# A change to a kernel

A Trainium2 kernel in Tile. Each change is traced through the code before it is run; then its result is given, and at the end why.

## The inputs

From the reference program:

~~~python
kernel_name = 'mk_conv_attn_hybrid_d4_conv_nchw256_a631f3'
~~~

The reference program's inputs, by name, type and shape:

~~~text
x: float32 [2, 256, 32, 32]
L0_conv_Wq: float32 [256, 256]
L0_conv_bq: float32 [256]
L0_conv_Wk: float32 [256, 256]
L0_conv_bk: float32 [256]
L0_conv_Wv: float32 [256, 256]
L0_conv_bv: float32 [256]
L0_conv_Wo: float32 [256, 256]
L0_conv_bo: float32 [256]
L1_conv_gn_w: float32 [256]
L1_conv_gn_b: float32 [256]
L1_conv_w_in: float32 [1536, 256]
L1_conv_w_out: float32 [256, 512]
L1_conv_b_out: float32 [256]
L2_attn_w_qkv: float32 [768, 256]
L2_attn_b_qkv: float32 [768]
L2_attn_rel_pos: float32 [8, 127]
L2_attn_w_out: float32 [256, 256]
L2_attn_b_out: float32 [256]
L2_ffn_Wr: float32 [256, 8]
L2_ffn_br: float32 [8]
L2_ffn_ln_g: float32 [8, 256]
L2_ffn_ln_b: float32 [8, 256]
L2_ffn_W1: float32 [8, 256, 1024]
L2_ffn_b1: float32 [8, 1024]
L2_ffn_W2: float32 [8, 1024, 256]
L2_ffn_b2: float32 [8, 256]
L3_attn_Wt: float32 [256, 32]
L3_attn_Wx: float32 [256, 32]
L3_attn_bh: float32 [32]
L3_attn_Wa: float32 [32, 1]
L3_attn_ba: float32 [1]
L3_ffn_gate_w: float32 [256, 8]
L3_ffn_gate_b: float32 [8]
L3_ffn_W1: float32 [8, 256, 512]
L3_ffn_b1: float32 [8, 512]
L3_ffn_W2: float32 [8, 512, 256]
L3_ffn_b2: float32 [8, 256]
~~~

## The kernel

This version passes the check below. Parts that the changes do not touch are left out, as marked.

~~~python
from contextlib import ExitStack
import numpy as np
import concourse.bacc as bacc
import concourse.bass as bass
import concourse.tile as tile
from concourse import mybir
from concourse._compat import with_exitstack
from concourse.ap import dram_disjoint_views
from concourse.bass_utils import run_bass_kernel_spmd
from concourse.masks import make_identity
F32 = mybir.dt.float32
BF16 = mybir.dt.bfloat16
# ... lines 13 to 18 left out
P = 128
B, C, N = 2, 256, 1024
T = B * N
NT = T // P
CC = C // P
CH = 512
# ... lines 25 to 28 left out
E = 8
# ... lines 30 to 35 left out
def drain(steps):
    while True:
        try:
            next(steps)
        except StopIteration as end:
            return end.value
class Steps:
    def __init__(self, steps):
        self.steps, self.done, self.value = steps, False, None
    def step(self):
        try:
            next(self.steps)
        except StopIteration as end:
            if not self.done:
                self.done, self.value = True, end.value
    def drain(self):
        while not self.done:
            self.step()
def broadcast(ap, shape):
    return ap.unsqueeze(len(shape) - 1).to_broadcast(shape)
class Stack:
# ... lines 57 to 82 left out
    def rsqrt(self, var, eps):
# ... lines 84 to 91 left out
        for _ in range(3):
# ... lines 93 to 134 left out
    def attention(self, chunks, pools):
        nc = self.nc
        p_t, p_o, p_r, sb = pools
# ... lines 138 to 141 left out
        def score(n):
# ... lines 143 to 145 left out
            for half in range(2):
                part = slice(64 * half, 64 * half + 64)
# ... lines 148 to 154 left out
            elif j == 1:
# ... lines 156 to 160 left out
        def accumulate(n):
# ... lines 162 to 165 left out
            for r, v in enumerate(c["v"](j)):
                for half in range(2):
                    part = slice(64 * half, 64 * half + 64)
                    nc.tensor.matmul(
                        c["po"][64 * r : 64 * r + 64, half, :], lhsT=v[part, :], rhs=e[part, r, :],
# ... lines 171 to 177 left out
        def divide(c):
# ... lines 179 to 191 left out
            for half in (slice(0, CH // 2), slice(CH // 2, CH)):
                nc.vector.reciprocal(den[:, half], total[:, half])
                nc.vector.tensor_tensor(to[:, half], o[:, 0, half], den[:, half], ALU.mult)
            nc.gpsimd.tensor_tensor(inverses, inverses, den, ALU.add)
        todo = {}
        later = lambda at, *fs: todo.setdefault(at, []).extend(fs)
        at = 0
        for i, c in enumerate(chunks):
# ... lines 200 to 202 left out
            later(at + 2, lambda c=c: divide(c))
            later(at + c.get("lag", 4), c["finish"])
            for k, extras in c.get("extras", {}).items():
                later(c["at"] + k, *extras)
            if i + 1 < len(chunks):
                later(at - 4, chunks[i + 1]["prepare"])
        chunks[0]["prepare"]()
        scored = 0
        for n in range(at + 5):
            ahead = 2 if 0 < n < at and steps[n][1] == 0 else 1
            while scored < min(n + ahead + 1, at):
# ... lines 214 to 220 left out
    def attention_pools(self, ctx):
        pool = lambda name, bufs: ctx.enter_context(self.tc.tile_pool(name=name, bufs=bufs, space=PSUM))
        sb = ctx.enter_context(self.tc.tile_pool(name="att_sb", bufs=2, side="right"))
        return pool("p_t", 2), pool("p_o", 1), pool("p_r", 2), sb
    def verdict(self):
# ... lines 226 to 228 left out
        with self.tc.tile_pool(name="vd_ps", bufs=1, space=PSUM) as psum:
# ... lines 230 to 249 left out
    def front(self, xT, weights, tokens, done):
# ... lines 251 to 253 left out
        with ExitStack() as ctx:
            first = ExitStack()
            pool = lambda on, name, **kw: on.enter_context(tc.tile_pool(name=name, **{"bufs": 1, **kw}))
            w, big = pool(first, "l0_w"), pool(first, "l0_big")
# ... lines 258 to 284 left out
            def chunk0(t, o):
                def finish():
                    if o == CC - 1:
                        output0(t)
                    if (t, o) == (NCH - 1, CC - 1):
                        first.close()
                        tokens()
                        pools1.append(pool(ctx, "l1_late", side="right"))
                cols = slice(t * CH, (t + 1) * CH)
                return {
# ... lines 295 to 303 left out
                    "finish": finish,
                }
            w1 = pool(ctx, "l1_w", side="right")
            pools1 = [pool(ctx, "l1_early", side="right")]
            two = pool(ctx, "l1_two", bufs=2, side="right")
            whole = w1.tile([P, P], F32, name="whole")
            nc.gpsimd.memset(whole, 1.0 / C)
# ... lines 311 to 364 left out
            def chunk1(b, pair, t):
# ... lines 366 to 368 left out
                def finish():
                    if pair == PAIRS - 1 and t == N // CH - 1:
                        output1(b)
                        done(b, bank)
# ... lines 373 to 377 left out
                return {
# ... lines 379 to 386 left out
                    "finish": finish,
# ... lines 388 to 401 left out
    def project0(self, pool, psum, xT, weights, to):
# ... lines 403 to 425 left out
        for t in range(NCH):
# ... lines 427 to 439 left out
            for o in range(CC):
                ps = project(wk, o, t)
                for r in range(2):
                    mine, other = (slice(64 * a, 64 * a + 64) for a in (r, 1 - r))
# ... lines 444 to 448 left out
                    nc.sync.dma_start(out=k[other, 2 * o + r, cols], in_=to)
            for o in range(CC):
                nc.vector.tensor_scalar(q[:, o, cols], project(wq, o, t), bq[:, o : o + 1], 0.125, ALU.add, ALU.mult)
            for i in range(t * CH // P, (t + 1) * CH // P):
                ps = psum.tile([P, C], F32, name="ps_v", tag="ps_row")
# ... lines 454 to 495 left out
    def window_attention(self, t, u, uT, weights, amid):
# ... lines 497 to 499 left out
        with ExitStack() as ctx:
            w = ctx.enter_context(tc.tile_pool(name="wa_w", bufs=1))
            sb = ctx.enter_context(tc.tile_pool(name="wa_sb", bufs=2))
            psum = lambda name, bufs: ctx.enter_context(tc.tile_pool(name=name, bufs=bufs, space=PSUM))
            p_mm, p_s, p_av = psum("wa_mm", 2), psum("wa_s", 1), psum("wa_av", 1)
            w_qkv, w_out, b_qk, b_v, b_out = weights
            ps = p_mm.tile([P, C], F32, name="ps_mm")
# ... lines 507 to 533 left out
            def project(g, part):
                to, first, name = ((q, 0, "qh"), (k, CC, "kh"))[part]
                to[g] = sb.tile([P, CC, CH], F32, name=name)
                for o in range(CC):
                    ps = p_mm.tile([P, CH], F32, name="ps_mm")
                    at = (first + o) * P
                    for c in range(CC):
                        nc.tensor.matmul(
                            ps, lhsT=w_qkv[:, c, at : at + P], rhs=uT[:, c, g * CH : (g + 1) * CH],
                            start=(c == 0), stop=(c == CC - 1),
                        )
                    bias_of = b_qk[:, first + o : first + o + 1]
                    nc.scalar.activation(to[g][:, o, :], ps, AF.Identity, bias=bias_of)
            def value(g):
                for i in range(4 * g, 4 * g + 4):
                    v[i] = sb.tile([P, C], F32, name="va", bufs=9)
                    ps = p_mm.tile([P, C], F32, name="ps_mm")
                    for c in range(CC):
                        nc.tensor.matmul(
                            ps, lhsT=uT[:, c, i * P : (i + 1) * P], rhs=w_qkv[:, c, 2 * C :],
# ... lines 554 to 556 left out
            def scores(g):
# ... lines 558 to 568 left out
                for n in range(4):
                    i = 4 * g + n
                    e[i] = sb.tile([P, Q, CC, WIN], F32, name="l", bufs=9)
                    of = last if (i + 1) % (N // P) == 0 else bias
                    nc.scalar.activation(e[i], s[:, :, n], AF.Exp, scale=float(D) ** -0.5)
                    nc.gpsimd.tensor_tensor(e[i], e[i], of, ALU.mult)
# ... lines 575 to 582 left out
            def values(i):
# ... lines 584 to 602 left out
                turn = lambda x: x.rearrange("p r (o q) -> p o r q", o=CC)
                nc.vector.reciprocal(rec, turn(to[:, :, 1, :]))
                outs[i] = sb.tile([P, CC, 2, WIN], F32, name="oT")
                nc.vector.tensor_tensor(outs[i], turn(to[:, :, 0, :]), rec, ALU.mult)
            def output(i):
                oT = outs.pop(i)
                ps = p_mm.tile([P, C], F32, name="ps_mm")
# ... lines 610 to 615 left out
            stages = (lambda g: project(g, 0), lambda g: project(g, 1), scores, value)
# ... lines 617 to 641 left out
    def tables(self):
# ... lines 643 to 645 left out
        tmp = ctx.enter_context(self.tc.tile_pool(name="dp_tmp", bufs=1))
# ... lines 647 to 661 left out
        before = tmp.tile([P, P], F32, name="dp_before")
# ... lines 663 to 666 left out
        self.before = tl("before_bf", [P, P], BF16)
        nc.vector.tensor_copy(self.before, before)
        W = N // P * E
# ... lines 670 to 675 left out
        later = tmp.tile([W, W + E], F32, name="dp_later")
        nc.vector.tensor_scalar(later, d, 0.0, None, ALU.is_gt)
        self.earlier = tl("earlier", [W, W + E], BF16)
        nc.vector.tensor_tensor(self.earlier, same, later, ALU.mult)
# ... lines 680 to 687 left out
    def route(self, pool, bank, uT, wr, br, normalise, top):
        nc = self.nc
        J = uT.shape[2] // CH
        NT = 4 * J
# ... lines 692 to 694 left out
        for c in range(CC):
            for j in range(J):
                nc.tensor.matmul(
                    wide[32 * j : 32 * j + 32, :], lhsT=wr[:, c, :], rhs=uT[:, c, j * CH : (j + 1) * CH],
# ... lines 699 to 726 left out
        for k, hot in enumerate((h0, h1)):
            nc.vector.tensor_reduce(top[:, k, :], left, AX.X, ALU.max)
            nc.vector.tensor_tensor(eq, left, broadcast(top[:, k, :], shape), ALU.is_equal)
# ... lines 730 to 736 left out
        if normalise:
            nc.vector.tensor_tensor(one, top[:, 0, :], top[:, 1, :], ALU.add)
            nc.vector.reciprocal(one, one)
            nc.vector.tensor_tensor(top, top, one.unsqueeze(1).to_broadcast([P, 2, NT]), ALU.mult)
        return h0, h1
    def dispatch(self, pool, keep, bank, hots, before=None):
        nc = self.nc
        tl = lambda name, shape, dtype=F32: pool.tile(shape, dtype, name=f"dp_{name}")
        NT = N // P
        W = NT * E
# ... lines 747 to 751 left out
        count = tl("count", [W, P], BF16)
        nc.vector.tensor_scalar(count, self.ones_bf[0:W, :], ps, None, ALU.mult)
        ps = bank(1)[:, 0 : W + E]
        nc.tensor.matmul(ps[:, W:], lhsT=count, rhs=self.earlier[:, W:], start=True, stop=True)
        nc.tensor.matmul(ps[:, 0:W], lhsT=count, rhs=self.earlier[:, 0:W], start=True, stop=False)
# ... lines 757 to 763 left out
        def blocks(to, count, add):
            nc.vector.tensor_scalar(turned_i, count, float(add), None, ALU.add)
# ... lines 766 to 769 left out
        if before is None:
# ... lines 771 to 777 left out
            first = 0
        else:
# ... lines 780 to 784 left out
            first = 1
# ... lines 786 to 823 left out
        for k in range(2):
            nc.vector.tensor_tensor(mine, place, hots[k], ALU.mult)
            nc.vector.tensor_reduce(slot[:, k, :], mine, AX.X, ALU.add)
        slot_i, low_i = tl("slot_i", [P, 2, NT], I32), tl("low_i", [P, 2, NT], I32)
        nc.vector.tensor_scalar(slot_i, slot, -1.0, None, ALU.add)
        nc.vector.tensor_scalar(low_i, slot_i, P - 1, None, ALU.bitwise_and)
        nc.vector.tensor_scalar(slot_i, slot_i, P.bit_length() - 1, None, ALU.arith_shift_right)
        low, high = tl("low", [P, 2, NT], BF16), tl("high", [P, 2, NT], BF16)
        nc.vector.tensor_copy(low, low_i)
        nc.vector.tensor_copy(high, slot_i)
        got = bank(0)[:, 0 : 2 * all_blocks].rearrange("p (w h) -> p w h", w=2)
        for k in range(2):
            yield
            at_lo = tl(f"at_lo{k}", [P, NT, P], BF16)
            nc.vector.tensor_tensor(
                at_lo, self.iota_lo.unsqueeze(1).to_broadcast([P, NT, P]),
                low[:, k, :].unsqueeze(2).to_broadcast([P, NT, P]), ALU.is_equal,
            )
            wide = [P, NT, all_blocks]
            at_hi = tl("at_hi", wide, BF16)
            what = tl(f"what{k}", [P, NT, 2, all_blocks], BF16)
            nc.vector.tensor_tensor(
                at_hi, self.iota_hi[:, 0:all_blocks].unsqueeze(1).to_broadcast(wide), broadcast(high[:, k, :], wide), ALU.is_equal
            )
            nc.vector.tensor_tensor(what[:, :, 0, :], at_hi, broadcast(self.number[:, first, k, :], wide), ALU.mult)
            nc.vector.tensor_scalar(what[:, :, 1, :], at_hi, self.partition, None, ALU.mult)
            for i in range(NT):
                nc.tensor.matmul(
                    got, lhsT=at_lo[:, i, :], rhs=what[:, i], start=(k == 0 and i == 0), stop=(k == 1 and i == NT - 1)
                )
        yield
        table = keep.tile([P, 2, all_blocks], F32, name="dp_table")
        nc.vector.tensor_copy(table, got)
        if before is not None:
            nc.vector.tensor_tensor(table[:, :, 0:BLOCKS], table[:, :, 0:BLOCKS], before[4], ALU.add)
        spare, row = tl("spare", [P, all_blocks]), tl("row", [P, all_blocks])
        nc.vector.scalar_tensor_tensor(spare, table[:, 0, :], 0.0, self.spare[:, 0:all_blocks], ALU.is_equal, ALU.mult)
        nc.vector.scalar_tensor_tensor(row, table[:, 0, :], float(P), spare, ALU.mult, ALU.add)
        nc.vector.tensor_tensor(row, row, table[:, 1, :], ALU.add)
        gives, takes = (keep.tile([P, all_blocks], U32, name=n) for n in ("gives", "takes"))
        nc.vector.tensor_scalar(gives, row, -float(P), None, ALU.add)
        nc.vector.tensor_scalar(takes, gives, N - 1, None, ALU.bitwise_and)
        if before is not None:
            image = tl("image", [P, all_blocks], U32)
            nc.vector.tensor_scalar(image, gives, 2 * N, None, ALU.bitwise_and)
            nc.vector.tensor_scalar(image, image, 1, None, ALU.logical_shift_right)
            nc.vector.tensor_tensor(takes, takes, image, ALU.bitwise_or)
        return takes, gives, expert_i, kept, table
    def experts(self, pools, banks, rows, given, slots, w1, w2, hid, scaled):
        nc = self.nc
        HB = hid // P
        HH = hid // CH
        count = len(given)
# ... lines 877 to 882 stand in the diff
        def fetch(b):
            ids[b] = nc.values_load(slots(b)[2][0:1, b : b + 1], engines=[SP], min_val=0, max_val=E - 1)
            first[b] = wp.tile([P, w1.shape[2]], F32, name="w1", tag="w1")
            nc.sync.dma_start(out=first[b], in_=w1[bass.ds(ids[b], 1)].rearrange("o p x -> p (o x)"))
        def gather(b):
            if b >= count:
                return
            tokens[b] = sb.tile([P, C], F32, name="xg", bufs=4)
            nc.gpsimd.indirect_dma_start(
                out=tokens[b], out_offset=None, in_=rows(b)[:, :], in_offset=index(slots(b)[0], b)
            )
        def fetch_second(b):
            second[b] = wp.tile([P, w2.shape[2]], F32, name="w2", tag="w2")
            nc.sync.dma_start(out=second[b], in_=w2[bass.ds(ids.pop(b), 1)].rearrange("o p x -> p (o x)"))
        def turn(b):
            x, a = tokens.pop(b), first[b]
            ps = banks["x"]()[:, 0:C].rearrange("p (c n) -> p c n", c=CC)
            for c in range(CC):
                nc.tensor.transpose(ps[:, c, :], x[:, c * P : (c + 1) * P], self.ident)
            xT = sb.tile([P, CC, P], F32, name="xgT")
            at = CC * hid + HB
            if scaled:
                for c in range(CC):
                    nc.vector.tensor_scalar(
                        xT[:, c, :], ps[:, c, :], a[:, at + c : at + c + 1],
                        a[:, at + CC + c : at + CC + c + 1], ALU.mult, ALU.add,
                    )
            else:
                nc.vector.tensor_copy(xT, ps)
            inputs[b] = xT
        def up(b, n):
            ps = banks["h"]()
            for c in range(CC):
                at = c * hid + n * CH
                nc.tensor.matmul(
                    ps, lhsT=inputs[b][:, c, :], rhs=first[b][:, at : at + CH],
                    start=(c == 0), stop=(c == CC - 1),
                )
            raw[b, n] = sb.tile([P, CH], F32, name="hp", bufs=3)
            nc.vector.tensor_copy(raw[b, n], ps)
        def middle(b, n):
            h = raw.pop((b, n))
            ps = banks["t"]()
            for j in range(CH // P):
                nc.tensor.transpose(ps[:, j * P : (j + 1) * P], h[:, j * P : (j + 1) * P], self.ident)
            hidden[b, n] = sb.tile([P, CH], F32, name="h", bufs=3)
            for j in range(CH // P):
                at = CC * hid + n * (CH // P) + j
                cols = slice(j * P, (j + 1) * P)
                nc.scalar.activation(hidden[b, n][:, cols], ps[:, cols], AF.Gelu, bias=first[b][:, at : at + 1])
        def down(b, n):
            if n == 0:
                sums[b] = banks["y"]()[:, 0:C]
            h = hidden.pop((b, n))
            for j in range(CH // P):
                at = (n * (CH // P) + j) * C
                nc.tensor.matmul(
                    sums[b], lhsT=h[:, j * P : (j + 1) * P], rhs=second[b][:, at : at + C],
                    start=(n == 0 and j == 0), stop=(n == HH - 1 and j == CH // P - 1),
                )
            if n == HH - 1:
                y = sb.tile([P, C], F32, name="y", bufs=3)
                nc.vector.tensor_tensor(y, sums.pop(b), second.pop(b)[:, HB * C : (HB + 1) * C], ALU.add)
                nc.gpsimd.indirect_dma_start(
# ... lines 947 to 955 stand in the diff
            if k + 3 < len(parts) and parts[k + 3][1] == 0:
                turn(parts[k + 3][0])
            if 0 <= k + 2 < len(parts):
                up(*parts[k + 2])
# ... lines 960 to 978 stand in the diff
        for k in range(2):
            nc.vector.scalar_tensor_tensor(t, y[:, k, :], top[:, k, i : i + 1], t, ALU.mult, ALU.add)
    UNITS = 32
    ROWS = P // UNITS
    GROUPS, FOURS = P // UNITS, UNITS // ROWS
    def additive_weights(self, w):
        nc = self.nc
        U, R, M = self.UNITS, self.ROWS, self.FOURS
        aa = {}
        for n in ("wt", "wx"):
            aa[n] = w.tile([P, CC, R, U], F32, name=f"sb_{n}")
            for r in range(R):
                nc.sync.dma_start(
                    out=aa[n][:, :, r, :], in_=self.ins[n].rearrange("(c p) u -> p c u", p=P)
                )
        for n in ("bh", "wa"):
            aa[n] = w.tile([P, 1], F32, name=f"sb_{n}")
            for r in range(R):
                nc.sync.dma_start(out=aa[n][r * U : (r + 1) * U, :], in_=self.ins[n])
        aa["ba"] = self.load_row(w, "ba")
        aa["pick"] = w.tile([P, M, U], F32, name="pick")
        nc.gpsimd.memset(aa["pick"], 0.0)
        flat = aa["pick"].rearrange("p m i -> p (m i)")
        for r in range(R):
            rows = slice(r * U, (r + 1) * U)
            nc.vector.tensor_copy(
                flat[rows, r : r + (M - 1) * (U + R) + 1 : U + R], aa["wa"][rows].to_broadcast([U, M])
            )
        self.additive_bound(w)
        aa["qb"] = w.tile([P, NT, U], F32, name="qb")
        aa["kT"] = w.tile([P, T], F32, name="kT")
        return aa
    def additive_project(self, aa, g, uT, bank):
        nc = self.nc
        U, R = self.UNITS, self.ROWS
        for n in ("wt", "wx"):
            ps = bank(0)
            for c in range(CC):
                nc.tensor.matmul(
                    ps, lhsT=aa[n][:, c].rearrange("p r u -> p (r u)"), rhs=uT[:, c, g * CH : (g + 1) * CH],
                    start=(c == 0), stop=(c == CC - 1),
                )
            if n == "wx":
                nc.vector.tensor_copy(aa["kT"][:, g * CH : (g + 1) * CH], ps)
                continue
            view = ps.rearrange("p (k r) -> p k r", r=R)
            for r in range(R):
                rows = slice(r * U, (r + 1) * U)
                nc.vector.tensor_scalar(
                    aa["qb"][rows, 4 * g : 4 * g + 4, :].rearrange("p i k -> p (i k)"),
                    view[rows, :, r], aa["bh"][rows], None, ALU.add,
                )
    def additive_attention(self, ctx, aa, t, u, light, done):
        tc, nc = self.tc, self.nc
        U, R, J, M = self.UNITS, self.ROWS, self.GROUPS, self.FOURS
        sb = ctx.enter_context(tc.tile_pool(name="aa_sb", bufs=1))
        p_e, p_t = (ctx.enter_context(tc.tile_pool(name=f"aa_{n}", bufs=1, space=PSUM)) for n in "et")
        groups = [(i, m) for i in range(NT) for m in range(M)]
        summed, scored = {}, {}
        def keys_and_queries(n, j):
            i, m = groups[n]
# ... lines 1040 to 1053 left out
                nc.scalar.activation(h, h, AF.Tanh)
        def score(n):
            i, m = groups[n]
            if m == 0:
                scored[i] = p_e.tile([P, 2, CH], F32, name="ps_e")
            h = summed.pop(n)
            for a in range(2):
                for j in range(J):
                    nc.tensor.matmul(
                        scored[i][U * j : U * (j + 1), a, :], lhsT=aa["pick"][:, m, :],
                        rhs=h[:, j, a * CH : (a + 1) * CH], start=(m == 0), stop=(m == M - 1),
                    )
        turned = {}
        def turn(i, p, a):
            if a == 0:
                turned[i] = sb.tile([P, N // P, P], F32, name="ptT")
            pt = p_t.tile([P, 4, P], F32, name="ps_pt")
            for j in range(4):
                nc.tensor.transpose(pt[:, j, :], p[:, (4 * a + j) * P : (4 * a + j + 1) * P], self.ident)
            nc.vector.tensor_copy(turned[i][:, 4 * a : 4 * a + 4, :], pt)
        def values(i, rec):
            b = i // (N // P)
            ptT = turned.pop(i)
            av = p_t.tile([P, 4, P], F32, name="ps_pt").rearrange("p k q -> p (k q)")[:, 0:C]
            for j in range(N // P):
                nc.tensor.matmul(
                    av, lhsT=ptT[:, j, :], rhs=u[:, b * (N // P) + j, :],
                    start=(j == 0), stop=(j == N // P - 1),
                )
            nc.vector.scalar_tensor_tensor(t[:, i, :], av, rec, t[:, i, :], ALU.mult, ALU.add)
        soft, due = {}, {}
        later = lambda n, *fs: due.setdefault(n, []).extend(fs)
        def softmax(*tiles):
            bias = self.small.tile([P, 1], F32, name="aa_bias")
            last = kept[tiles[-1]][1][:, N - 1 : N]
            nc.vector.scalar_tensor_tensor(bias, last, 0.0, aa["ba"], ALU.mult, ALU.add)
            for i in tiles:
                soft[i] = self.additive_softmax(bias, *kept.pop(i))
        def finish(i):
            values(i, soft.pop(i)[1])
            done(i)
        kept = {}
        def keep(i, aside):
            p, pe = sb.tile([P, N], F32, name="p", bufs=2), scored.pop(i).rearrange("p a b -> p (a b)")
            if aside:
                for a in range(2):
                    nc.vector.tensor_copy(p[:, a * CH : (a + 1) * CH], pe[:, a * CH : (a + 1) * CH])
            kept[i] = p, (p if aside else pe)
        for i in range(NT):
            n = (i + 1) * M
            aside = i % 2 == 0 and i < NT - 2
            later(n, lambda i=i, aside=aside: keep(i, aside))
            if aside:
                continue
# ... lines 1108 to 1119 stand in the diff
                tangents(n)
            todo = due.pop(n, [])
            if n % M == 0:
                while todo:
                    todo.pop(0)()
            if n < len(groups):
                score(n)
            for f in todo:
                f()
            yield n
    def additive_softmax(self, ba, p, pe):
        nc = self.nc
        s, rec = (self.small.tile([P, 1], F32, name=f"aa_{n}") for n in ("s", "rec"))
        nc.scalar.activation(p, pe, AF.Exp, bias=ba, accum_out=s)
        nc.vector.reciprocal(rec, s)
        return p, rec
    def additive_bound(self, w):
        nc = self.nc
        U = self.UNITS
        row = w.tile([1, U + 1], F32, name="ab_row")
        nc.sync.dma_start(out=row[:, 0:U], in_=self.ins["wa"].rearrange("u o -> o u"))
        nc.sync.dma_start(out=row[:, U:], in_=self.ins["ba"].unsqueeze(0))
        size = w.tile([1, U + 1], F32, name="ab_size")
        nc.vector.scalar_tensor_tensor(size, row, -1.0, row, ALU.mult, ALU.max)
        nc.vector.tensor_reduce(self.bound, size, AX.X, ALU.add)
    def image(self, xT, b):
        nc = self.nc
        for c in range(CC):
            src = self.ins["x"][b, c * P : (c + 1) * P, :]
            nc.sync.dma_start(out=xT[:, c, b * N : (b + 1) * N - SHIFT], in_=src[:, SHIFT:])
            nc.scalar.dma_start(out=xT[:, c, (b + 1) * N - SHIFT : (b + 1) * N], in_=src[:, :SHIFT])
    def run(self):
        tc, nc, ins = self.tc, self.nc, self.ins
        PER = N // P
        with ExitStack() as ctx:
            window = ExitStack()
            xw = window.enter_context(tc.tile_pool(name="wa_in", bufs=1, side="right"))
            with tc.tile_pool(name="xT", bufs=1, side="right") as xp:
                xT = xp.tile([P, CC, T], F32, name="xT")
                self.image(xT, 0)
                have, windows = {}, []
                def weights():
                    windows.extend(self.window_weights(xw))
                    return self.layer1_weights(xp)
                def tokens():
                    tok = ctx.enter_context(tc.tile_pool(name="tok", bufs=1))
                    for name, shape in (
                        ("t", [P, NT, C]), ("u", [P, NT, C]), ("uT", [P, CC, T]), ("mv", [P, 4, NT, 2])
                    ):
                        have[name] = tok.tile(shape, F32, name=name)
                def stats(which, i):
                    self.token_stats(have["mv"][:, which, i], have["t"][:, i])
                def norm(which, g, bank):
                    tiles = slice(4 * g, 4 * g + 4)
                    t, u, uT, mv = (have[n] for n in ("t", "u", "uT", "mv"))
                    rs = self.normalise(u[:, tiles], t[:, tiles], mv[:, which, tiles], 1e-5)
                    self.to_channels(uT[:, :, g * CH : (g + 1) * CH], u[:, tiles], bank)
                    return mv[:, which, tiles, 1], rs
                def norms(which, b, bank):
                    tiles = slice(b * PER, (b + 1) * PER)
                    t, u, uT, mv = (have[n] for n in ("t", "u", "uT", "mv"))
# ... lines 1181 to 1183 left out
                    for g in range(tiles.start // 4, tiles.stop // 4):
                        self.to_channels(uT[:, :, g * CH : (g + 1) * CH], u[:, 4 * g : 4 * g + 4], bank)
                    return mv[:, which, tiles, 1], rs
                def done(b, bank):
                    for i in range(b * PER, (b + 1) * PER):
                        ps = bank(0)[:, 0:C].rearrange("p (c d) -> p c d", c=CC)
# ... lines 1190 to 1197 left out
                self.front(xT, weights, tokens, done)
                t, u, uT = (have[n] for n in ("t", "u", "uT"))
                self.tables()
            aa = self.additive_weights(ctx.enter_context(tc.tile_pool(name="aa_w", bufs=1)))
            enter = lambda on, name, **kw: on.enter_context(tc.tile_pool(name=name, **{"bufs": 1, **kw}))
            def in_turn(pool, tag, n):
                return lambda k=0: pool.tile([P, CH], F32, name=f"bk_{tag}", tag=tag, bufs=n)
            keep = [[enter(ctx, f"keep{layer}{b}") for b in range(B)] for layer in range(2)]
            lists = enter(ctx, "lists")
            routers = []
            for weight, bias in (("wr", "br"), ("gate_w", "gate_b")):
                pool = enter(ctx, f"w_{weight}")
                routers.append((self.router(pool, weight), self.load_row(pool, bias)))
            shape = [2 * T + BOTH * P, C]
            rows = [[tc.dram_tile([N, C], F32, name=f"rows{b}") for b in range(B)]]
            given = [[tc.dram_tile(shape, F32, name=f"given{b}") for b in range(B)]]
            all_rows, all_given = tc.dram_tile([T, C], F32, name="rows"), tc.dram_tile(shape, F32, name="given")
            rows.insert(0, [all_rows[b * N : (b + 1) * N] for b in range(B)])
            top = [[keep[layer][b].tile([P, 2, PER], F32, name="top") for b in range(B)] for layer in range(2)]
            def ready(layer, b, bank, before=None):
                mine = slice(b * PER, (b + 1) * PER)
                wr, br = routers[layer]
                if layer == 0:
                    found = norms(1, b, bank)
                    yield
                    self.norm_again(u[:, mine], *found, 1e-5)
                for g in range(2 * b, 2 * b + 2):
                    if layer == 1:
                        norm(3, g, bank)
                    at = g * CH - b * N
                    nc.sync.dma_start(
                        out=rows[layer][b][at : at + CH].rearrange("(k p) c -> p k c", p=P),
                        in_=u[:, 4 * g : 4 * g + 4],
                    )
                    yield
                hots = yield from self.route(
                    lists, bank, uT[:, :, b * N : (b + 1) * N], wr, br, layer == 0, top[layer][b]
                )
                return (yield from self.dispatch(lists, keep[layer][b], bank, hots, before and before.value))
            inv = ExitStack()
            experts_sb = lambda: enter(ctx, "ex_sb", bufs=2)
            sb = experts_sb() if self.GUARDED else None
            self.start_extreme(inv)
            now = {}
            bank = lambda k=0: now["bank"](k)
            ahead = Steps(ready(0, 0, bank))
            def amid(i, of, free):
                if i < NT - 5:
                    now["bank"] = of
                    if i >= PER:
                        ahead.step()
                    return
                now["bank"] = free
                for _ in range(3):
                    ahead.step()
                if i == NT - 1:
                    ahead.drain()
            self.window_attention(t, u, uT, windows, amid)
            sb = sb or experts_sb()
            main = enter(ctx, "ex_ps", space=PSUM)
            banks = {tag: in_turn(main, tag, n) for tag, n in (("x", 1), ("h", 2), ("t", 1), ("y", 1))}
            def mixture(layer, wp, rows, given, count, slots):
                names = ("l2_w1", "l2_w2") if layer == 0 else ("l3_w1", "l3_w2")
                return self.experts(
# ... lines 1262 to 1272 stand in the diff
                    norm(2, g, bank)
                    yield
                    self.additive_project(aa, g, uT, bank)
# ... lines 1276 to 1282 stand in the diff
                    at = (i - 3) * P
                    for c in range(CC):
                        ps = bank()
                        for k in range(4):
                            nc.tensor.transpose(
                                ps[:, k * P : (k + 1) * P], t[:, b * PER + i - 3 + k, c * P : (c + 1) * P],
                                self.ident,
                            )
                        y = of.tile([P, CH], F32, name="y_f", bufs=4)
                        nc.scalar.copy(y, ps)
                        to = self.out[b, c * P : (c + 1) * P, :]
                        n = min(CH, N - SHIFT - at)
                        nc.sync.dma_start(out=to[:, at + SHIFT : at + SHIFT + n], in_=y[:, :n])
                        if n < CH:
                            nc.scalar.dma_start(out=to[:, : CH - n], in_=y[:, n:])
            with ExitStack() as side:
                bank = in_turn(enter(side, "side_ps", space=PSUM), "m", 3)
                now["bank"] = bank
                ahead.drain()
                weights = ExitStack()
                window.close()
                wp = enter(weights, "ex_w2", bufs=2, side="right")
                other = Steps(ready(0, 1, bank, ahead))
                second = Steps(mixture(
                    0, wp, lambda b: rows[0][0] if b < SURE else all_rows, all_given, BOTH, lambda b: (ahead if b < SURE else other).value
                ))
                for k in range(2 * BLOCKS + 3):
                    if k > 1:
                        other.step()
                    if k == 2 * SURE - 5:
                        other.drain()
                        self.extreme(other.value[4][:, 0, 0:1])
                        inv.close()
                    second.step()
                for k, _ in enumerate(prepare(0, bank, enter(side, "outputs2"), PER, nc.sync, nc.scalar)):
                    if k == 2 or k >= PER:
                        second.step()
            with ExitStack() as ad:
                half = PER * self.FOURS
                bank = banks["h"]
                then = Steps(prepare(1, bank, sb, 3, nc.sync, nc.sync))
                routed = Steps(ready(1, 0, bank))
                first = None
                for n in self.additive_attention(
                    ad, aa, t, u, lambda n: half - 14 <= n < half + 20, lambda i: stats(3, i)
                ):
                    if n < half - 2:
                        if n % 2 == 0:
                            second.step()
                        if n > half - 15:
                            second.drain()
                            then.step()
                        if n == half - 3:
# ... lines 1336 to 1346 stand in the diff
                bank = in_turn(enter(side, "side_ps2", space=PSUM), "m", 3)
                other = Steps(ready(1, 1, bank))
                while not other.done:
                    other.step()
                    first.step()
# ... lines 1352 to 1358 stand in the diff
            weights.close()
class General(Stack):
    GUARDED = False
    def front(self, xT, weights, tokens, done):
        self.image(xT, 1)
        self.layer0(xT)
        self.layer1(xT, *weights())
        tokens()
        with self.tc.tile_pool(name="tok_ps", bufs=4, space=PSUM) as psum:
            for b in range(B):
                done(b, lambda k: psum.tile([P, CH], F32, name="tr"))
    def attention(self, chunks, pools):
        nc = self.nc
        p_s, p_t, p_o, p_r, sb = pools
        def scan(chunk):
            q, k = chunk["q"](), chunk["k"]()
            nk = k.shape[1]
            nm = self.small.tile([P, 4], F32, name="nm")
            for s in range(4):
                m = self.small.tile([P, nk // CH], F32, name="m", tag=f"m{nk}")
                for j in range(nk // CH):
                    ps = p_s.tile([P, CH], F32, name="ps_scan")
                    nc.tensor.matmul(
                        ps, lhsT=q[0:64, s * P : (s + 1) * P], rhs=k[0:64, j * CH : (j + 1) * CH],
                        start=True, stop=True,
                    )
                    nc.vector.tensor_reduce(m[:, j : j + 1], ps, AX.X, ALU.max)
                nc.vector.tensor_reduce(nm[:, s : s + 1], m, AX.X, ALU.max, negate=True)
            return nm
        def row(chunk, nm):
            q = chunk["q"]()
            ps = p_r.tile([P, CH], F32, name="ps_row")
            for s in range(4):
                nc.tensor.transpose(ps[0:1, s * P : (s + 1) * P], nm[:, s : s + 1], self.ident)
            nc.vector.tensor_copy(q[64:65, :], ps[0:1, :])
        def weigh(chunk, after):
            q, k, v = chunk["q"](), chunk["k"](), chunk["v"]
            n = k.shape[1] // P
            po = p_o.tile([P, CH], F32, name="ps_o")
            ready = []
            def accumulate():
                i, e = ready.pop(0)
                nc.tensor.matmul(po, lhsT=v(i), rhs=e, start=(i == 0), stop=(i == n - 1))
            for i in range(n):
                ps = p_t.tile([P, CH], F32, name="ps_t")
                nc.tensor.matmul(ps, lhsT=k[:, i * P : (i + 1) * P], rhs=q, start=True, stop=True)
                e = sb.tile([P, CH], F32, name="e", bufs=4)
                nc.scalar.activation(e, ps, AF.Exp)
                ready.append((i, e))
                if i >= 2:
                    accumulate()
                if i == 2:
                    after()
            while ready:
# ... lines 1413 to 1416 left out
            chunk["finish"]()
# ... lines 1418 to 1430 left out
        sb = ctx.enter_context(self.tc.tile_pool(name="att_sb", bufs=2))
        return pool("p_s", 3), pool("p_t", 2), pool("p_o", 2), pool("p_r", 1), sb
    def layer0(self, xT):
        tc, nc = self.tc, self.nc
        with ExitStack() as ctx:
# ... lines 1436 to 1446 left out
            with tc.tile_pool(name="l0_xn", bufs=1) as xp, tc.tile_pool(
                name="l0_ps", bufs=4, space=PSUM
            ) as psum:
# ... lines 1450 to 1479 left out
                for weight, bias, to, scale in ((wk, bk, kT, 1.0), (wq, bq, qT, 0.125)):
                    for o in range(CC):
                        for t in range(NCH):
# ... lines 1483 to 1489 left out
                            for r in range(2):
                                at = (2 * o + r) * T + t * CH
                                half = slice(64 * r, 64 * r + 64)
                                nc.vector.tensor_scalar(
                                    to[0:64, at : at + CH], ps[half, :], bias[half, o : o + 1],
                                    scale, ALU.add, ALU.mult,
                                )
                for i in range(NT):
                    ps = psum.tile([P, C], F32, name="ps_v", tag="ps_row")
# ... lines 1499 to 1520 left out
            def chunk(t, h):
# ... lines 1522 to 1525 left out
                return {
# ... lines 1527 to 1531 left out
                    "finish": lambda: output(t) if h == 3 else None,
                }
            self.attention([chunk(t, h) for t in range(NCH) for h in range(4)], pools)
    def layer1(self, xT, w_in, w_out, gn_w, gn_b, b_out):
        tc, nc = self.tc, self.nc
        HEADS, HID = 8, 512
        with ExitStack() as ctx:
# ... lines 1539 to 1542 left out
            nc.gpsimd.memset(whole, 1.0 / C)
# ... lines 1544 to 1617 left out
            def chunk(b, h, t):
# ... lines 1619 to 1624 left out
                return {
# ... lines 1626 to 1630 left out
                    "finish": lambda: output(b) if h == HEADS - 1 and t == N // CH - 1 else None,
# ... lines 1632 to 1637 left out
    def window_attention(self, t, u, uT, weights, amid):
        tc, nc = self.tc, self.nc
        H, D = 8, 32
        with ExitStack() as ctx:
            w = ctx.enter_context(tc.tile_pool(name="wa_w", bufs=1))
            sb = ctx.enter_context(tc.tile_pool(name="wa_sb", bufs=2))
            psum = lambda name, bufs: ctx.enter_context(tc.tile_pool(name=name, bufs=bufs, space=PSUM))
# ... lines 1645 to 1666 left out
            def project(g):
                q[g] = sb.tile([D, H, CH], F32, name="qh")
                k[g] = sb.tile([D, H, CH], F32, name="kh")
                for o in range(2 * CC):
                    ps = p_mm.tile([P, CH], F32, name="ps_mm")
                    for c in range(CC):
                        nc.tensor.matmul(
                            ps, lhsT=w_qkv[:, c, o * P : (o + 1) * P], rhs=uT[:, c, g * CH : (g + 1) * CH],
# ... lines 1675 to 1683 left out
            def scores(i):
# ... lines 1685 to 1689 left out
                ps = p_mm.tile([P, C], F32, name="ps_mm")
                for c in range(CC):
                    nc.tensor.matmul(
                        ps, lhsT=uT[:, c, i * P : (i + 1) * P], rhs=w_qkv[:, c, 2 * C :],
# ... lines 1694 to 1717 left out
            def values(i):
# ... lines 1719 to 1737 left out
                ps = p_mm.tile([P, C], F32, name="ps_mm")
# ... lines 1739 to 1742 left out
                y = sb.tile([P, C], F32, name="y")
# ... lines 1744 to 1780 left out
def _laid_out(i):
    a = {k: np.asarray(v) for k, v in i.items()}
    return {
        "x": a["x"].reshape(B, C, N),
# ... lines 1785 to 1798 left out
        "b_qk": _columns(a["L2_attn_b_qkv"][: 2 * C]),
        "b_v": a["L2_attn_b_qkv"][2 * C :],
        "b_v_cols": _columns(a["L2_attn_b_qkv"][2 * C :]),
# ... lines 1802 to 1819 left out
def kernel(**inputs):
# ... lines 1821 to 1828 left out
    out = nc.dram_tensor("out", (B, C, N), F32, kind="ExternalOutput").ap()
# ... lines 1830 to 1832 left out
    return r.results[0]["out"].reshape(B, C, 32, 32)
~~~

## The check

Each version is built for the chip and then run in the instruction-level simulator with its race detector on. The run must end, and the outputs must be finite and agree with the reference within bounds. A version can fail by a data race, a semaphore race, a deadlock, NaN or inf, wrong values, a read of memory that it has not written, or a refusal by the build. The simulator fills memory that was never written with NaN and refuses most reads of bytes that still belong to an earlier tile. Tile gives a tile its slot at its first write; tiles of one tag take their slots in the order in which the code first writes them, while other ready work may be reordered; a deadlock over slots is found when the kernel is built. The race detector takes semaphore waits and drains, with what follows from them, as order. Queue order serves between TensorE's matmuls and transposes, except in the row-tile case below; on another engine it does not order a compute instruction's write after an earlier compute instruction's read, whatever the distance. It also counts as data races, when nothing orders them, two engines on one PSUM bank and 32-partition quadrant, reads included; two matmuls from different row tiles of one tiling mode into one bank and quadrant; and two Pool instructions in which different Q7 cores both read or both write the same 16 partitions, the cores being counted from each operand's start partition. A wait on an engine's compute instruction covers its earlier compute instructions. Most reads of SBUF or PSUM bytes last written under another tensor's name are refused, padding included.

## Change 1, to the kernel above

~~~diff
--- before.py
+++ after.py
@@ -877,6 +877,7 @@
         SP = mybir.EngineType.SP
         wp, sb = pools
         ahead = wp.bufs
+        near = min(ahead, 3)
         index = lambda a, b: bass.IndirectOffsetOnAxis(ap=a[:, b : b + 1], axis=0)
         parts = [(b, n) for b in range(count) for n in range(HH)]
         ids, first, second, tokens, inputs, raw, hidden, sums = {}, {}, {}, {}, {}, {}, {}, {}
@@ -947,9 +948,11 @@
                     out=given[b], out_offset=index(slots(b)[1], b), in_=y, in_offset=None
                 )
         for b in range(ahead):
-            gather(b)
+            if b <= near:
+                gather(b)
             fetch(b)
-        gather(ahead)
+        if ahead <= near:
+            gather(ahead)
         for b in range(ahead):
             fetch_second(b)
         for k in range(-3, len(parts)):
@@ -960,19 +963,19 @@
             if 0 <= k + 1 < len(parts):
                 b, n = parts[k + 1]
                 middle(b, n)
-                if n == HH - 1 and b + ahead < count:
-                    fetch(b + ahead)
-                    gather(b + ahead + 1)
+                if n == HH - 1:
+                    if b + ahead < count:
+                        fetch(b + ahead)
+                    gather(b + near + 1)
             if k >= 0:
                 b, n = parts[k]
                 down(b, n)
                 if n == HH - 1 and b + ahead < count:
                     fetch_second(b + ahead)
             yield True
-    def combine(self, sb, t, given, top, i, queues, bufs=3):
+    def combine(self, y, t, given, top, i, queues):
         nc = self.nc
         n = top.shape[2]
-        y = sb.tile([P, 2, C], F32, name="yt", bufs=bufs)
         for k in range(2):
             at = (k * n + i) * P
             queues[k].dma_start(out=y[:, k, :], in_=given[at : at + P, :])
@@ -1108,12 +1111,12 @@
             tiles = (i,) if i >= NT - 2 else (i - 1, i)
             later(n, lambda tiles=tiles: softmax(*tiles))
             for k, tile_of in enumerate(tiles):
-                later(n + 2 + 3 * k, lambda i=tile_of: turn(i, soft[i][0], 0))
-                later(n + 3 + 3 * k, lambda i=tile_of: turn(i, soft[i][0], 1))
-                later(n + 4 + 3 * k, lambda i=tile_of: finish(i))
+                later(n + 3 + 2 * k, lambda i=tile_of: turn(i, soft[i][0], 0))
+                later(n + 4 + 2 * k, lambda i=tile_of: turn(i, soft[i][0], 1))
+                later(n + 5 + 2 * k, lambda i=tile_of: finish(i))
         add(0)
         add(1)
-        for n in range(len(groups) + 5):
+        for n in range(len(groups) + 6):
             if n + 2 < len(groups):
                 add(n + 2)
             if n < len(groups):
@@ -1262,11 +1265,11 @@
                     (wp, sb), banks, rows, dram_disjoint_views(given[:, :], count), slots,
                     *(ins[n] for n in names), 1024 if layer == 0 else 512, layer == 0,
                 )
-            def third(b, slots):
+            def third(b, slots, wp):
                 return mixture(1, wp, lambda _: rows[1][b], given[0][b], BLOCKS, lambda _: slots)
             def prepare(b, bank, of, bufs, *queues):
                 for i in range(b * PER, (b + 1) * PER):
-                    self.combine(of, t[:, i], all_given[b * 2 * N : (b + 1) * 2 * N], top[0][b], i - b * PER, queues, bufs)
+                    self.combine(of.tile([P, 2, C], F32, name="yt", bufs=bufs), t[:, i], all_given[b * 2 * N : (b + 1) * 2 * N], top[0][b], i - b * PER, queues)
                     stats(2, i)
                     yield
                 for g in range(2 * b, 2 * b + 2):
@@ -1276,7 +1279,8 @@
                     yield
             def end(b, bank, of):
                 for i in range(PER):
-                    self.combine(of, t[:, b * PER + i], given[0][b], top[1][b], i, (nc.sync, nc.scalar), PER)
+                    y = uT.rearrange("p c (a d) -> p (c a) d", d=CH)[:, i].rearrange("p (k c) -> p k c", k=2)
+                    self.combine(y, t[:, b * PER + i], given[0][b], top[1][b], i, (nc.sync, nc.scalar))
                     yield
                     if i % 4 != 3:
                         continue
@@ -1336,11 +1340,11 @@
                             then.drain()
                             weights.close()
                             wp = enter(weights, "ex_w3", bufs=3, side="right")
-                    elif n > half + 6 and not routed.done:
+                    elif n > half + 7 and not routed.done:
                         routed.step()
                     elif routed.done:
                         if first is None:
-                            first = Steps(third(0, routed.value))
+                            first = Steps(third(0, routed.value, wp))
                         if n % 4 == 0:
                             first.step()
             with ExitStack() as side:
@@ -1352,7 +1356,7 @@
                 first.drain()
                 of = enter(side, "outputs3")
                 ending = Steps(end(0, bank, of))
-                for _ in third(1, other.value):
+                for _ in third(1, other.value, enter(side, "ex_w4", bufs=5)):
                     ending.step()
                 ending.drain()
                 drain(end(1, bank, of))
~~~

### Trace

1. The hunks, in order.
   - `near = min(ahead, 3)` is new in `experts`.
   - The opening gathers are limited to `b <= near`. Tag `xg`, 4 slots.
   - In the loop, `gather(b + near + 1)` leaves the `b + ahead < count` guard.
   - `combine` takes `y` instead of a pool.
   - The turn and finish offsets in `additive_attention` move, and the range grows to `len(groups) + 6`. Tags `ptT`, `ps_pt`, `p`.
   - `third` takes `wp`.
   - `prepare` makes the `yt` tile itself.
   - `end` uses views of `uT` as landing buffers.
   - `routed` starts after `half + 7`.
   - The second `third` gets its own pool `ex_w4` with 5 slots for each of tags `w1` and `w2`.

2. `experts`, layer 0: `ahead` = 2, so `near` = 2. The opening loop gathers 0 and 1, and `if ahead <= near` gathers 2. In the loop, `gather(b + 3)` equals the old `gather(b + ahead + 1)`. The lost guard differs only when b+2 >= count. Then b+3 >= count as well, and `if b >= count: return` closes it. With `ex_w3`, `ahead` = 3 and `near` = 3, and the trips are likewise identical.

3. `experts` with `ex_w4`: `ahead` = 5, `near` = 3. With hid 512, HH = 1, so `parts` is (b, 0).
   - Opening: gathers 0 to 3 and fetches 0 to 4; `5 <= 3` is false, so no gather 5. The four `xg` slots are full.
   - k=-3: `turn(0)`.
   - k=-2: `turn(1)`, `up(0)`.
   - k=-1: `turn(2)`, `up(1)`, `middle(0)`, `fetch(5)`, `gather(4)`. Slot 0 of `xg` was last read by `turn(0)`, traced before.
   - k=0: `turn(3)`, then `gather(5)`.
   - k=1: `turn(4)` pops `tokens[4]`, gathered two trips earlier.
   - At the end, `gather` beyond count returns. No key is missing at a `turn`.

4. Can the five-deep weight slots cycle? `fetch(b + 5)` comes after `middle(b)`, the last reader of `first[b]` (its bias), since `up(b)` came a trip earlier. `fetch_second(b + 5)` follows `down(b)`, whose add pops `second[b]`. Each new first write is traced after the last reader of its slot, so no wait points forward. `ids` holds five SP values at the opening, against three before; the register limit is not printed.

5. Does `fetch(b)` for b up to 4 stay inside the count? BLOCKS is in left-out lines. 1024 tokens with two choices make 2048 rows, at least 16 blocks of 128, so 4 is in range.

6. `combine`: the printed body uses only `y`, `t`, `given`, `top`, `i`, `queues` and `n`. The removed `sb` and `bufs` have no other use there. Both callers are changed: `prepare` passes `of.tile([P, 2, C], F32, name="yt", bufs=bufs)`, the same shape, name and slot count as before.

7. `additive_attention`: M = 8, 128 groups. For tiles (6, 7), n = 64: turns of 6 at 67 and 68, `finish(6)` at 69, turns of 7 at 69 and 70, `finish(7)` at 71.
   - Does `turn(7, ..., 0)` overwrite the single `ptT` slot at 69 before `values(6)` reads it? Registration runs through k=0 first, so `due[69]` lists `finish(6)` and then `turn(7)`. `turned.pop(6)` and its matmuls precede the new tile's first write, and Tile's release orders the slot.
   - `ps_pt` with one slot is used serially: av of 6 is read by the vector multiply-add, then the transposes of 7 begin.

8. The `p` tag has two slots. `keep(8)` writes at n=72, after `finish(7)` at 71 and after the last transposes of 6 at 68. Tile 14 is alone: n=120, turns at 123 and 124, finish at 125. Tile 15: n=128, turns at 131 and 132, finish at 133. `range(134)` reaches 133, so no due function is dropped.

9. Does `routed` see all statistics of batch 0? `finish(7)` calls `done(7)` at n=71; `n > half + 7` first holds at 72. The normalisation is traced afterwards. About sixty trips remain, so `first` has ample time to be made. The exact yield count of `route` and `dispatch` lies partly in left-out lines, but the start shifted by only one trip.

10. `third(0, routed.value, wp)` gets `ex_w3`, entered at `half - 3`, the pool it read by closure before. The later `third(1, ...)` starts after `first.drain()`, so the shared `xg`, `hp`, `h` and `y` tags have no interleaved generators.

11. The `uT` view: `uT` is [P, 2, 2048]. "p c (a d) -> p (c a) d" with d=512 gives 2·4 = 8 rows of 512. The strides merge, 4·512 = 2048. `[:, i]` with i up to 7 fits PER = 8; splitting 512 into k=2 gives [P, 2, 256]. Dim 0 stays the partitions and each half is contiguous, which the DMA accepts.

12. Who else needs `uT` then? The last writers are `norm(3, g, bank)` inside `ready(1, 1, bank)`, and the last printed reader there is the router matmul. `while not other.done` finishes that tracing before `ending` exists. The attention used `kT`, `qb` and `u`. The DMA writes go to the same tile under the same name, so Tile adds the waits on the earlier PE reads and copy writes. Both halves of each view are written before the two multiply-adds read them.

13. `end(1)` writes the same eight views again. Each DMA is a write after the Vector reads of `end(0)`, in the same tile, so a semaphore orders it. The sync and scalar queues write disjoint halves of one view. Output comes from `t` through PSUM and `y_f`, not from `uT`.

14. Space: `ex_w4` holds w1 rows of 2·512+4 = 1028 floats (4112 B) and w2 rows of 4·256+256 = 1280 floats (5120 B). Five each make 46,160 B. `outputs3` loses eight `yt` tiles, 16,384 B, leaving `y_f` at 8,192 B. The rows in the new pools total 54,352 B on the left, before padding, and `ex_w3` remains on the right.
   - `aa_sb`, open with the same `ex_w3` beside it, is closed by then. It held `p` 8 KiB, `ptT` 4 KiB and the `h` tiles of 16 KiB each. `add(n + 2)` before `score(n)` suggests three of those, about 60 KiB.
   - The exact total cannot be formed, since the `h` tile's lines are left out, but the new demand appears to fit in what was freed.

15. Pool nesting: `side` enters `side_ps2`, `outputs3` and then `ex_w4`, and unwinds in reverse before `weights.close()`. The weights in `ex_w4` are written by SP loads under their own names before `up` and `down` read them.

16. Weighing: no fault stands. The riskiest new access is the DMA into `uT` while it doubles as a landing buffer. It is closed by `while not other.done` tracing every router read first, and by the tile keeping one name. The remaining doubt is the unseen SBUF total with five weight slots. The version is expected to pass.

Verdict before the run: it passes the check (chance of passing: 86 in 100).

### Result

The version passed the check. It also gave the right result on a Trainium2 chip.

## Why change 1 passed

A near version read memory that it had not written, or went out of bounds:

~~~text
RuntimeError: Attempt to read data for sbuf tensor mv_6899 (id: 615) accessed memory that's potentially conflicting with
  - k_130 (line 265, id: 31)
~~~

From that version to this one:

~~~diff
--- before.py
+++ after.py
@@ -1117,5 +1117,5 @@
         add(0)
         add(1)
-        for n in range(len(groups) + 5):
+        for n in range(len(groups) + 6):
             if n + 2 < len(groups):
                 add(n + 2)
@@ -1341,5 +1341,5 @@
                             weights.close()
                             wp = enter(weights, "ex_w3", bufs=3, side="right")
-                    elif n > half + 6 and not routed.done:
+                    elif n > half + 7 and not routed.done:
                         routed.step()
                     elif routed.done:
~~~

The easiest place to break is the last trip of `additive_attention`. The change moves the finish of a lone tile from `n + 4` to `later(n + 5 + 2 * k, ...)`. For tile 15, n = 16·8 = 128, so `finish(15)` is due at 133. `range(len(groups) + 6)` is `range(134)`, and its last trip pops that entry. Before the change the finish was due at 132, which `range(133)` covered.

The near version has the new offsets but still `range(len(groups) + 5)`, ending at 132. There `finish(15)` is never traced. That drops the `values` sum for tile 15 and `done(15)`, the `stats(3, i)` that writes `mv[:, 3, 15]`. Later `norm(3, g, bank)` in `ready(1, 1, bank)` normalises tiles 12 to 15 and reads those bytes.

The message fits: a read of `mv_6899` meets bytes last held by `k_130`, an earlier tile. The message does not name the reading instruction; it is likely that normalisation. The rule, from the check and the message, is that most reads of bytes last written under another tensor's name are refused. The code shows who should have written them. The other differing line is not the fault: `n > half + 6` first holds at 71, and `finish(7)` is traced in trip 71 before its `yield n`, so batch 0's statistics are complete either way.

The trace in hindsight. The forecast was right. Step 8 decided it: it ran tile 15 to 133 and matched that with `range(134)`. Step 8's trips 123, 124, 125 and 131, 132, 133, step 7's 67 to 71, and step 14's 46,160 and 54,352 bytes all recount.

Step 14 guessed three `h` tiles and took the width 1028 from indexing, since the deciding lines are left out. Step 5 leaned on an unprinted BLOCKS, and step 4 left the register limit open. The successful build and run settle that space and registers suffice.

To carry over. When deferred work keyed by trip number is moved later, recompute the last due trip against the loop's range: an entry past the end is silently dropped, and whatever only it should have written is read unwritten.
